# A change to a kernel

A Trainium2 kernel in raw Bass. Each change is traced through the code before it is run; then its result is given, and at the end why.

## The inputs

From the reference program:

~~~python
kernel_name = 'mk_xattn_ffn_d1_seqx_r4_3d6867'
~~~

The reference program's inputs, by name, type and shape:

~~~text
x: float32 [8, 512, 256]
ctx_1024: float32 [8, 512, 256]
L0_xattn_w_sim: float32 [768]
L0_xattn_b_sim: float32 [1]
L0_xattn_W_qv: float32 [1024, 256]
L0_xattn_b_qv: float32 [256]
L0_ffn_ln_g: float32 [256]
L0_ffn_ln_b: float32 [256]
L0_ffn_Wq: float32 [256, 1024]
L0_ffn_Wk: float32 [256, 1024]
L0_ffn_Wv: float32 [256, 1024]
L0_ffn_q_scale: float32 [16, 1, 64]
L0_ffn_k_scale: float32 [16, 1, 64]
L0_ffn_Wo: float32 [1024, 256]
L0_ffn_gate_w: float32 [256, 8]
L0_ffn_gate_b: float32 [8]
L0_ffn_w1: float32 [8, 256, 1024]
L0_ffn_b1: float32 [8, 1024]
L0_ffn_w2: float32 [8, 1024, 256]
L0_ffn_b2: float32 [8, 256]
~~~

## The kernel

This version passes the check below. Parts that the changes do not touch are left out, as marked.

~~~python
from contextlib import ExitStack
import concourse.bass as bass
from concourse import mybir
f32 = mybir.dt.float32
f32r = mybir.dt.float32r
bf16 = mybir.dt.bfloat16
ALU = mybir.AluOpType
ACT = mybir.ActivationFunctionType
AX = mybir.AxisListType
P = 128
CHUNKS, ROWS, D = 8, 512, 256
TT = ROWS // P
KT = D // P
HEADS, DH = 16, 64
PAIRS = HEADS // 2
E, FF = 8, 1024
EPS = 1e-5
QK_SCALE = 10.0
# ... lines 19 to 24 stand in the diff
    with ctx:
        rows = ctx.enter_context(nc.sbuf_tensor("param_rows", [N_COLS, P], f32))
        cols_ps = ctx.enter_context(nc.psum_tensor("psum_columns", [P, 512], f32))
        sem = lambda name: ctx.enter_context(nc.semaphore(name))
# ... lines 29 to 31 left out
        block = ctx.enter_context(nc.Block())
        @block.sync
        def _(sp):
            for at, src, n in ((COL_WSIM, w_sim, 6), (COL_G, ln_g, 2), (COL_B, ln_b, 2)):
                sp.dma_start(rows[at:at + n, :], src.rearrange("(r p) -> r p", p=P)).then_inc(rows_loaded, 16)
            for at, src in ((COL_QS, q_scale), (COL_KS, k_scale)):
                sp.dma_start(rows[at:at + PAIRS, :], src.rearrange("(r h) a d -> r (h a d)", h=2)).then_inc(rows_loaded, 16)
            sp.dma_start(rows[COL_B1:N_COLS, :], b1.rearrange("e (f p) -> (e f) p", p=P)).then_inc(rows_loaded, 16)
        @block.gpsimd
        def _(pool):
            nc.gpsimd.memset(ident[:, :], 0.0).then_inc(ident_zero, 1)
            nc.gpsimd.memset(ones[:, :], 1.0).then_inc(consts_done, 1)
            nc.gpsimd.memset(neg_half[:, :], -0.5).then_inc(consts_done, 1)
            nc.gpsimd.memset(T["mask"][:, :], 0.0).then_inc(ident_zero, 1)
            pool.wait_ge(ident_zero, 2)
            nc.gpsimd.affine_select(out=T["mask"][:, :], in_=T["mask"][:, :], compare_op=ALU.is_ge, fill=MASKED,
                                    base=0, pattern=[[-1, P]], channel_multiplier=1).then_inc(ident_done, 1)
            nc.gpsimd.affine_select(out=ident[:, :], in_=ident[:, :], compare_op=ALU.not_equal, fill=1.0,
                                    base=0, pattern=[[-1, P]], channel_multiplier=1).then_inc(ident_done, 1)
        @block.scalar
        def _(act):
            act.dma_start(T["gate_w"][:, :, :], gate_w.rearrange("(k p) e -> p k e", p=P)).then_inc(gate_loaded, 16)
            act.dma_start(T["gate_b"][:, :], gate_b.unsqueeze(0)).then_inc(gate_loaded, 16)
            act.wait_ge(gate_loaded, 32)
        @block.tensor
        def _(pe):
            pe.wait_ge(rows_loaded, 96)
            pe.wait_ge(ident_done, 2)
            nc.tensor.transpose(cols_ps[:, 0:N_COLS], rows[:, :], ident[0:N_COLS, 0:N_COLS]).then_inc(cols_ready, 1)
        @block.vector
        def _(dve):
            dve.wait_ge(cols_ready, 1)
            nc.vector.tensor_copy(columns[:, :], cols_ps[:, 0:N_COLS]).then_inc(cols_done, 1)
            dve.wait_ge(cols_done, 1)
            nc.vector.scalar_tensor_tensor(out=T["qk_scale"][:, :], in0=columns[:, COL_QS:COL_QS + PAIRS],
                                           scalar=QK_SCALE, in1=columns[:, COL_KS:COL_KS + PAIRS],
                                           op0=ALU.mult, op1=ALU.mult).then_inc(cols_done, 1)
            dve.wait_ge(ident_done, 2)
            nc.vector.tensor_copy(T["ident_b"][:, :], ident[:, :]).then_inc(cols_done, 1)
            dve.wait_ge(consts_done, 2)
def cross_attention_phase(nc, T, x, context, W_qv, b_qv, b_sim, Wq, Wk, Wv, Wo, x1_dram):
    ident, ones, neg_half, columns = T["ident"], T["ones"], T["neg_half"], T["columns"]
    hT_all, self_raw = T["hT_all"], T["self_raw"]
    ctx = ExitStack()
    with ctx:
        sb = lambda name, shape, dt=f32: ctx.enter_context(nc.sbuf_tensor(name, shape, dt))
        pair = lambda name, shape: (sb(name + "_hi", shape, f32r), sb(name + "_lo", shape, f32r))
        sem = lambda name: ctx.enter_context(nc.semaphore(name))
# ... lines 80 to 129 left out
        cx_loaded, w_loaded, qkv_loaded = sem("cx_loaded"), sem("wqv_loaded"), sem("qkv_loaded")
# ... lines 131 to 146 left out
            sem, ("hc_ready", "binv_done", "hc_done", "wmix_done", "wmix_hi", "wmix_split"))
        x1_ready, x1_done, x1_stats, x1_mv, x1_var, x1_rstd, h_done, hT_ready, hT_done, x1_stored = map(
            sem, ("x1_ready", "x1_done", "x1_stats", "x1_mv", "x1_var", "x1_rstd", "h_done", "hT_ready", "hT_done", "x1_stored"))
# ... lines 150 to 156 stand in the diff
            step(CHUNKS - 2, CHUNKS - 1, None, 0)
            step(CHUNKS - 1, None, None, 1)
        @block.sync
        def _(sp):
            def load(q):
                sp.wait_ge(enc_done, q)
                sp.wait_ge(xb_done, q)
                sp.dma_start(xr[:, :, :], x[bass.ds(q, 1), :, :].rearrange("c (t p) d -> p (c t) d", p=P)).then_inc(x_loaded, 16)
# ... lines 165 to 171 stand in the diff
            def prepare(q):
                pool.wait_ge(enc_var, q + 1)
                nc.gpsimd.tensor_tensor(rstd[:, :], veps[:, :], neg_half[:, 0:TT], ALU.pow).then_inc(enc_rstd, 1)
            def with_bias(q, odd, first):
                pool.wait_ge(x_loaded, q * 16 + 16)
                if not first:
                    pool.wait_ge(x1_done, q * 4 - 4)
                nc.gpsimd.tensor_tensor(xb[odd][:, :, :], xr[:, :, :],
                                        bqv_rows[:, :].unsqueeze(1).to_broadcast([P, TT, D]), ALU.add).then_inc(xb_done, 1)
            def step(m, n, q, odd):
                if n is not None:
                    pool.wait_ge(cx_hi, n + 1)
                    nc.gpsimd.tensor_tensor(cx_s[1][:, :, :], cx[:, :, :], cx_s[0][:, :, :].bitcast(f32),
                                            ALU.subtract).then_inc(cx_split, 1)
                if m is not None:
                    for k in range(KT):
                        pool.wait_ge(prod_hi, m * 2 + (k + 1))
                        nc.gpsimd.tensor_tensor(prod_s[1][:, k, :], prod[:, k, :], prod_s[0][:, k, :].bitcast(f32),
                                                ALU.subtract).then_inc(prod_split, 1)
                if q is not None:
                    prepare(q)
                if m is not None:
                    pool.wait_ge(x1_var, m + 1)
                    nc.gpsimd.tensor_tensor(rstd1[:, :], veps1[:, :], neg_half[:, 0:TT], ALU.pow).then_inc(x1_rstd, 1)
                    pool.dma_start(x1_dram[bass.ds(m, 1), :, :, :].rearrange("c t p d -> p (c t) d"),
                                   x1[:, :, :]).then_inc(x1_stored, 16)
                if q is not None:
                    with_bias(q, odd, m is None)
            prepare(0)
            pool.wait_ge(bias_loaded, 32)
            with_bias(0, 0, True)
            steps(nc.gpsimd, step)
            pool.wait_ge(x1_stored, 16 * CHUNKS)
        @block.scalar
        def _(act):
# ... lines 207 to 217 left out
            def step(m, n, q, odd):
# ... lines 219 to 271 left out
        def _(dve):
# ... lines 273 to 300 left out
            def step(m, n, q, odd):
# ... lines 302 to 377 left out
                if n is not None:
# ... lines 379 to 390 left out
                    for t in range(TT):
                        dve.wait_ge(pT_hi, n * 4 + (t + 1))
                        here = slice(t * P, (t + 1) * P)
# ... lines 394 to 413 left out
        def _(pe):
# ... lines 415 to 424 left out
            def features(m, t, odd):
                pe.wait_ge(x1_done, m * 4 + max(t - 1, 0))
                here = slice(t * P, (t + 1) * P)
# ... lines 428 to 432 left out
            def step(m, n, q, odd):
# ... lines 434 to 445 left out
                if m is not None:
# ... lines 447 to 449 left out
                    for k in range(KT):
                        cols = slice(k * P, (k + 1) * P)
                        products(HQ[:, k, :], range(TT), lambda a, j: cx_s[a][:, j, cols],
                                 lambda b, j: probT_s[b][:, j, :]).then_inc(hq_ready, 1)
                if n is not None:
# ... lines 455 to 457 left out
                    for t in range(TT):
# ... lines 459 to 462 left out
                        here = slice(t * P, (t + 1) * P)
# ... lines 464 to 481 left out
                if n is not None:
                    pe.wait_ge(mcol_done, n + 1)
                    nc.tensor.transpose(BATT[0:1, 8:8 + P], mcol[:, :], ident[:, :]).then_inc(mcolT_ready, 1)
# ... lines 485 to 507 left out
                if m is not None:
                    pe.wait_ge(h_done, m + 1)
                    pe.wait_ge(pT_split, m * 4 + 8 if n is not None else m * 4 + 4)
# ... lines 511 to 517 stand in the diff
    PC = 2 * DH
    U = 2 * TT
    BLOCKS = 13
    CU, CO, CT = PAIRS * U, PAIRS * 2, PAIRS * TT
    order = [(hh, t) for hh in range(2) for t in reversed(range(TT))]
    ctx = ExitStack()
    with ctx:
        sb = lambda name, shape, dt=f32: ctx.enter_context(nc.sbuf_tensor(name, shape, dt))
        split = lambda name, shape: (sb(name + "_hi", shape, f32r), sb(name + "_lo", shape, f32r))
        sem = lambda name: ctx.enter_context(nc.semaphore(name))
        with nc.sbuf_tensor("spare", [P, PAIRS, ROWS], f32) as spare:
# ... lines 529 to 534 stand in the diff
        qT_s = [split(f"qT_s{i}", [P, ROWS]) for i in range(2)]
        kT_s = [split(f"kT_s{i}", [P, ROWS]) for i in range(2)]
# ... lines 537 to 539 left out
        prob = sb("prob_b", [P, 2, ROWS])
        probT_s = [split(f"pT_s{i}", [P, BLOCKS, P]) for i in range(2)]
        scaled = sb("scaled", [P, ROWS])
# ... lines 543 to 548 left out
        g_exp = sb("g_exp", [P, TT, E])
        A = ctx.enter_context(nc.psum_tensor("psum_project", [P, 3, 512], f32))
# ... lines 551 to 556 stand in the diff
            sem, ("proj_ready", "qk_copied", "v_hi", "v_split", "sq_done", "ssq_sum", "ssq_done", "norm_pow", "k_done"))
        (qT_ready, qT_hi, qT_split, kT_ready, kT_hi, kT_split) = map(
# ... lines 559 to 561 left out
        (rinv_done, rinv_wide, rinv_kept, o_ready, o_scaled, o_hi, o_split, wo_ready, wo_copied) = map(
            sem, ("brinv_done", "rinv_wide", "rinv_kept", "o_ready", "o_scaled", "o_hi", "o_split", "wo_ready", "wo_copied"))
# ... lines 564 to 568 left out
        block = ctx.enter_context(nc.Block())
        def pairs(engine, begin, pair, finish, after):
            def chunk(c, more):
                g0 = c * PAIRS if isinstance(c, int) else engine.snap(c * PAIRS)
                pair(c, g0, 0, 0, True, False, True, True)
                with engine.Fori(0, 2) as i:
                    for step in (1, 2):
                        p = engine.snap(i * 2 + step)
                        pair(c, engine.snap(g0 + p), p, step % 2, False, False, True, True)
                for p in range(5, PAIRS):
                    fresh = p == PAIRS - 1
                    pair(c, plus(engine, g0, p), p, p % 2, False, fresh, more or not fresh, p < PAIRS - 2)
                finish(c, more)
            begin()
            chunk(0, True)
            with engine.Fori(1, CHUNKS - 1) as c:
                chunk(c, True)
            chunk(CHUNKS - 1, False)
            after(CHUNKS - 1)
        def plus(engine, g, n):
            return g + n if isinstance(g, int) else engine.snap(g + n)
# ... lines 590 to 595 stand in the diff
                if t == 0:
                    past(pool, exp_done, g * U - U)
                    past(pool, o_split, heads_split)
                pool.wait_ge(ssq_done, g * TT + (t + 1))
                nc.gpsimd.tensor_tensor(rnorm[odd][:, t, :, :], ssq[:, t, :, :],
                                        neg_half[:, 0:4].rearrange("p (a h) -> p a h", h=2), ALU.pow).then_inc(norm_pow, 1)
            def v_low(g, odd):
                pool.wait_ge(v_hi, g + 1)
                nc.gpsimd.tensor_tensor(v_s[odd][1][:, :, :], qkv[:, :, 2, :], v_s[odd][0][:, :, :].bitcast(f32),
                                        ALU.subtract).then_inc(v_split, 1)
            def attn_low(g, p, hh):
                pool.wait_ge(o_hi, g * 2 + (hh + 1))
                rows = slice(hh * DH, (hh + 1) * DH)
                nc.gpsimd.tensor_tensor(attnT_s[1][rows, bass.ds(p, 1), :], scaled[rows, :].unsqueeze(1),
                                        attnT_s[0][rows, bass.ds(p, 1), :].bitcast(f32), ALU.subtract).then_inc(o_split, 1)
            def begin():
                for t in range(TT):
                    powers(0, t, 0, 0)
                v_low(0, 0)
            def pair(c, g, p, odd, start, fresh, more, ahead):
                nxt = plus(pool, g, 1)
                if fresh:
                    pool.wait_ge(o_split, g * 2 - 1)
                    attn_low(g - 1, p - 1, 1)
                if more:
                    for t in range(TT):
                        powers(nxt, t, 1 - odd, g * 2 if start or fresh else g * 2 - 1)
                    v_low(nxt, 1 - odd)
                    pool.wait_ge(v_split, g + 2)
                if not start and not fresh:
                    attn_low(g - 1, p - 1, 1)
                past(pool, o_split, g * 2)
                attn_low(g, p, 0)
            def finish(c, more):
                pool.wait_ge(o_split, c * CO + CO)
                pool.wait_ge(n_var, c + 1)
                nc.gpsimd.tensor_tensor(rstd[:, :], veps[:, :], neg_half[:, 0:TT], ALU.pow).then_inc(n_rstd, 1)
            pairs(nc.gpsimd, begin, pair, finish, lambda c: None)
        @block.scalar
        def _(act):
            def split_h(c):
                past(act, proj_ready, c * CT)
                nc.scalar.activation(h_s[0][:, :, :], hT_all[:, bass.ds(c, 1), :, :].rearrange("p c k n -> p (c k) n"),
                                     ACT.Copy).then_inc(h_hi, 1)
            def from_projection(g, t):
# ... lines 641 to 644 left out
                act.wait_ge(proj_ready, g * TT + (t + 1))
                nc.scalar.activation(qkv[:, t, :, :], A[:, t % 3, 0:3 * PC].rearrange("p (a n) -> p a n", a=3), ACT.Copy).then_inc(qk_copied, 1)
# ... lines 647 to 649 left out
            def v_high(g, odd):
                past(act, o_ready, g * 2 - 2)
                act.wait_ge(qk_copied, g * TT + TT)
                nc.scalar.activation(v_s[odd][0][:, :, :], qkv[:, :, 2, :], ACT.Copy).then_inc(v_hi, 1)
            def q_high(g, p, odd):
                act.wait_ge(qT_ready, g + 1)
                past(act, s_ready, g * U - U)
                nc.scalar.activation(qT_s[odd][0][:, :], A[:, 1, :], ACT.Copy, scale=qk_scale[:, bass.ds(p, 1)]).then_inc(qT_hi, 1)
            def k_high(g, odd):
                act.wait_ge(kT_ready, g + 1)
                nc.scalar.activation(kT_s[odd][0][:, :], A[:, 2, :], ACT.Copy).then_inc(kT_hi, 1)
            def exponentials(g, u, odd):
                hh, t = order[u]
                past(act, pT_ready, g * U + (u - 1))
                act.wait_ge(nmax_done, g * U + (u + 1))
                n = (t + 1) * P
                nc.scalar.activation(prob[:, u % 2, 0:n], S[:, u % 2, 0:n], ACT.Exp, bias=nrowmax[:, u:u + 1],
                                     scale=rnorm[odd][:, t, 0, hh:hh + 1], accum_out=rowsum[:, u:u + 1]).then_inc(exp_done, 1)
            def probT_high(g, u):
                hh, t = order[u]
                if t == TT - 1:
                    past(act, o_ready, g * 2 + (hh - 1))
                act.wait_ge(pT_ready, g * U + (u + 1))
# ... lines 673 to 679 stand in the diff
            def attn_high(c, g, p, hh):
                past(act, wo_ready, c * TT)
                act.wait_ge(o_scaled, g * 2 + (hh + 1))
                rows = slice(hh * DH, (hh + 1) * DH)
                nc.scalar.activation(attnT_s[0][rows, bass.ds(p, 1), :], scaled[rows, :].unsqueeze(1), ACT.Copy).then_inc(o_hi, 1)
            def output_transposed(c, k):
                act.wait_ge(n_ready, c * KT + (k + 1))
                nc.scalar.activation(hT_now[:, k, :], O[:, :], ACT.Identity, scale=columns[:, COL_G + k:COL_G + k + 1],
# ... lines 688 to 691 left out
            def begin():
                for p in range(PAIRS):
# ... lines 694 to 696 left out
                    ins.then_inc(w_hi, 1)
# ... lines 698 to 703 left out
                nc.scalar.activation(wo_s[0][:, :, :], wo_raw, ACT.Copy).then_inc(wo_hi, 1)
# ... lines 705 to 755 left out
        def _(dve):
# ... lines 757 to 768 left out
            def key_norms(g, t, odd):
                dve.wait_ge(norm_pow, g * TT + (t + 1))
                here = qkv[:, t, 1, :].rearrange("p (h d) -> p h d", d=DH)
# ... lines 772 to 779 left out
            def maximum(g, u, odd):
                hh, t = order[u]
# ... lines 782 to 786 left out
            def probT_low(g, u):
                hh, t = order[u]
# ... lines 789 to 791 left out
            def inverse(g, hh):
                dve.wait_ge(exp_done, g * U + (hh + 1) * TT)
                half = slice(hh * TT, (hh + 1) * TT)
# ... lines 795 to 870 left out
            def finish(c, more):
# ... lines 872 to 889 left out
                for t in range(TT):
                    here = spare[:, 0:2, t * P:(t + 1) * P]
# ... lines 892 to 899 left out
        def _(pe):
# ... lines 901 to 930 left out
            def logits(g, u, odd):
                hh, t = order[u]
# ... lines 933 to 941 left out
                nc.tensor.matmul(S[:, u % 2, t * P:n], ident_b[:, :], mask[:, :], start=False, stop=True,
                                 skip_group_check=True).then_inc(s_ready, 1)
# ... lines 944 to 980 left out
            def gates(c):
                pe.wait_ge(hT_done, c * KT + KT)
                for t in range(TT):
                    here = slice(t * P, (t + 1) * P)
# ... lines 985 to 1038 left out
            def finish(c, more):
# ... lines 1040 to 1047 left out
                pe.wait_ge(o_split, c * CO + (CO - 2))
                pe.wait_ge(rinv_kept, c * CO + CO)
                for t in range(TT):
# ... lines 1051 to 1053 left out
                    for i, (a, b, p) in enumerate(steps):
                        if t == 0 and i == len(steps) - len(THREE):
                            pe.wait_ge(o_split, c * CO + CO)
# ... lines 1057 to 1066 left out
def experts_phase(nc, T, ln_g, ln_b, w1, b2, w2, x1_dram, out):
    hT_all, gate_all, columns = T["hT_all"], T["gate_all"], T["columns"]
    ident, neg_half = T["ident"], T["neg_half"]
    moe_sum = hT_all[:, :, :, :].rearrange("p c k n -> p c (k n)").rearrange("p c (t d) -> p c t d", d=D)
    KT, FT = D // P, FF // P
    LAST = E - 1
    ctx = ExitStack()
# ... lines 1074 to 1092 stand in the diff
        veps = sb("veps2", [P, TT], f32)
        rstd = sb("rstd2", [P, TT], f32)
        H = ctx.enter_context(nc.psum_tensor("psum_hid", [P, 4, 512], f32))
        O = ctx.enter_context(nc.psum_tensor("psum_out", [P, 4, 2, D], f32))
        w_loaded = sem("w_loaded")
        b2_loaded = sem("b2_loaded")
        norm_loaded = sem("norm_loaded")
        w_hi_done = sem("w_hi_done")
# ... lines 1101 to 1106 stand in the diff
        sum_begun = sem("sum_begun")
        hid_ready = sem("hid_ready")
        gelu_done = sem("gelu_done")
# ... lines 1110 to 1112 left out
        sum_done = sem("sum_done")
        x1_loaded = sem("x1_loaded")
        stats_done = sem("stats_done")
# ... lines 1116 to 1121 stand in the diff
        block = ctx.enter_context(nc.Block())
        def experts(engine, run):
            run(0, 0, True, False)
            with engine.Fori(0, (E - 2) // 2) as i:
# ... lines 1126 to 1148 stand in the diff
                    sp.wait_ge(x1_loaded, 16 * c)
                else:
                    sp.wait_ge(w_split, 8 * E)
                sp.dma_start(x1c[:, :, :], x1_dram[c, :, :, :].rearrange("t p d -> p t d")).then_inc(x1_loaded, 16)
                sp.wait_ge(y_done, c + 1)
                sp.dma_start(out[c, :, :].rearrange("(t p) d -> p t d", p=P), moe_sum[:, c, :, :]).then_inc(stored, 16)
            sp.wait_ge(stored, 16 * CHUNKS)
        @block.gpsimd
        def _(pool):
# ... lines 1158 to 1176 stand in the diff
                    if not first or f >= 2:
# ... lines 1178 to 1188 stand in the diff
            def split_weights(e, odd, i):
                cols = bass.ds(i * 512, 512)
                nc.vector.tensor_copy(w_hi[odd][:, cols], w_raw[:, cols]).then_inc(w_hi_done, 1)
# ... lines 1192 to 1210 stand in the diff
                dve.wait_ge(hid_hi_done, base + (f + 1))
                nc.vector.tensor_tensor(hid_lo[:, f % 4, :], hid[:, f % 2, :], hid_hi[:, f % 4, :].bitcast(f32),
                                        ALU.subtract).then_inc(hid_split, 1)
            def slot_free(base, f, begun):
                if begun or f >= 4:
# ... lines 1216 to 1221 stand in the diff
                for t in range(TT):
                    ins = nc.vector.scalar_tensor_tensor(
                        out=moe_sum[:, bass.ds(c, 1), t, :], in0=O[:, bass.ds(half + t // 2, 1), t % 2, :],
# ... lines 1225 to 1231 stand in the diff
                ins.then_inc(stats_done, 1)
                dve.wait_ge(stats_done, c + 1)
                for t in range(TT):
                    ins = nc.vector.bn_aggr(mv[:, t, :], bn[:, t, :])
# ... lines 1236 to 1258 stand in the diff
                        split_hidden(base, f)
                        if f == 1:
# ... lines 1261 to 1282 stand in the diff
                at = k * FF + f * P
                return (w_hi, w_lo)[half][odd][:, at:at + P]
            def weights2(odd, half, f):
                at = W1_COLS + f * D
                return (w_hi, w_lo)[half][odd][:, at:at + D]
            def up(odd, c, f, base):
# ... lines 1289 to 1291 left out
                for i, (a, b, k) in enumerate(steps):
                    ins = nc.tensor.matmul(H[:, f % 4, :], weights1(odd, a, k, f),
                                           (h_hi, h_lo)[b][:, bass.ds(c, 1), k, :],
                                           start=i == 0, stop=i == len(steps) - 1)
                ins.then_inc(hid_ready, 1)
            def down(odd, f, n):
                pe.wait_ge(hid_split, n * FT + (f + 1))
                half = n % 2 * 2
                for t in range(TT):
                    for i, (a, b) in enumerate(((0, 0), (1, 0), (0, 1))):
                        tokens = (hid_hi, hid_lo)[a][:, f % 4, t * P:(t + 1) * P]
                        ins = nc.tensor.matmul(O[:, bass.ds(half + t // 2, 1), t % 2, :], tokens, weights2(odd, b, f),
# ... lines 1304 to 1349 stand in the diff
                     gate_w, gate_b, w1, b1, w2, b2, out):
    x1_dram = nc.dram_tensor("x1_kept", (CHUNKS, TT, P, D), f32, kind="Internal").ap()
    with ExitStack() as ctx:
        T = {}
        for name, shape, dt in (("hT_all", [P, CHUNKS, KT, ROWS], f32), ("gate_all", [P, CHUNKS, TT, E], f32),
                                ("columns", [P, N_COLS], f32), ("ident", [P, P], f32), ("ident_b", [P, P], bf16),
                                ("mask", [P, P], bf16), ("ones", [P, P], f32), ("neg_half", [P, 8], f32),
                                ("qk_scale", [P, PAIRS], f32), ("gate_w", [P, KT, E], f32), ("gate_b", [1, E], f32)):
            T[name] = ctx.enter_context(nc.sbuf_tensor(name, shape, dt))
        setup_phase(nc, T, w_sim, ln_g, ln_b, q_scale, k_scale, gate_w, gate_b, b1)
# ... lines 1360 to 1366 stand in the diff
        'L0_ffn_gate_w', 'L0_ffn_gate_b', 'L0_ffn_w1', 'L0_ffn_b1', 'L0_ffn_w2', 'L0_ffn_b2']
_OUTS = [((8, 512, 256), 'float32')]
# ... lines 1369 to 1386 left out
~~~

## The check

Each version is built for the chip and then run in the instruction-level simulator with its race detector on. The run must end, and the outputs must be finite and agree with the reference within bounds. A version can fail by a data race, a semaphore race, a deadlock, NaN or inf, wrong values, a read of memory that it has not written, or a refusal by the build. The simulator fills memory that was never written with NaN and refuses most reads of bytes that still belong to an earlier tile.

## Change 1, to the kernel above

~~~diff
--- before.py
+++ after.py
@@ -19,6 +19,11 @@
 MASKED = -1e30
 COL_WSIM, COL_G, COL_B, COL_QS, COL_KS, COL_B1 = 0, 6, 8, 10, 18, 26
 N_COLS = COL_B1 + E * FF // P
+def load_expert(queue, w_raw, w1, w2, e, loaded):
+    queue.dma_start(w_raw[:, 0:KT * FF].rearrange("p (k f) -> p k f", k=KT),
+                    w1[bass.ds(e, 1), :, :].rearrange("e (k p) f -> p (e k) f", p=P)).then_inc(loaded, 16)
+    queue.dma_start(w_raw[:, KT * FF:].rearrange("p (k f) -> p k f", k=FF // P),
+                    w2[bass.ds(e, 1), :, :].rearrange("e (k p) f -> p (e k) f", p=P)).then_inc(loaded, 16)
 def setup_phase(nc, T, w_sim, ln_g, ln_b, q_scale, k_scale, gate_w, gate_b, b1):
     ident, ones, neg_half, columns = T["ident"], T["ones"], T["neg_half"], T["columns"]
     ctx = ExitStack()
@@ -150,7 +155,9 @@
         block = ctx.enter_context(nc.Block())
         def steps(engine, step):
             step(None, 0, 1, 1)
-            with engine.Fori(0, (CHUNKS - 2) // 2) as i:
+            step(0, 1, 2, 0)
+            step(1, 2, 3, 1)
+            with engine.Fori(1, (CHUNKS - 2) // 2) as i:
                 for odd in range(2):
                     m = engine.snap(i * 2 + odd)
                     step(m, m + 1, m + 2, odd)
@@ -165,7 +172,8 @@
                 sp.wait_ge(cxT_ready, q * 2)
                 sp.wait_ge(cx_split, q)
                 sp.dma_start(cx[:, :, :], context[bass.ds(q, 1), :, :].rearrange("c (t p) d -> p (c t) d", p=P)).then_inc(cx_loaded, 16)
-            with sp.Fori(0, CHUNKS) as q:
+            load(0)
+            with sp.Fori(1, CHUNKS) as q:
                 load(q)
         @block.gpsimd
         def _(pool):
@@ -511,7 +519,7 @@
                     for k in range(KT):
                         transposes(k, [h[:, t, k * P:(k + 1) * P] for t in range(TT)]).then_inc(hT_ready, 1)
             steps(nc.tensor, step)
-def self_attention_phase(nc, T):
+def self_attention_phase(nc, T, w1, w2):
     ident, ident_b, mask, ones = T["ident"], T["ident_b"], T["mask"], T["ones"]
     neg_half, columns, qk_scale = T["neg_half"], T["columns"], T["qk_scale"]
     hT_all, gate_all, self_raw = T["hT_all"], T["gate_all"], T["self_raw"]
@@ -529,6 +537,8 @@
             pass
         attnT_s = split("attnT_s", [P, PAIRS, ROWS])
         hT_now = spare[:, 2:2 + KT, :]
+        with nc.sbuf_tensor("w_raw_early", [P, KT * FF + FF // P * D], f32) as w_raw_early:
+            T["w_raw_early"] = w_raw_early
         wqkv_s = split("wqkv_s", [P, KT, PAIRS, 3, PC])
         wo_s = split("wo_s", [P, PAIRS, D])
         h_s = split("hT_s", [P, KT, ROWS])
@@ -551,6 +561,7 @@
         S = ctx.enter_context(nc.psum_tensor("psum_logits", [P, 2, 512], f32))
         PT = ctx.enter_context(nc.psum_tensor("psum_probT", [P, 2, 512], f32))
         O = ctx.enter_context(nc.psum_tensor("psum_attn", [P, 512], f32))
+        expert_loaded = sem("expert_loaded")
         (w_hi, w_split, wo_hi, wo_split, h_hi, h_split) = map(
             sem, ("sw_hi", "sw_split", "wo_hi", "wo_split", "bh_hi", "bh_split"))
         (proj_ready, qk_copied, v_hi, v_split, sq_done, ssq_sum, ssq_done, norm_pow, k_done) = map(
@@ -590,6 +601,11 @@
         def past(engine, semaphore, count):
             if not (isinstance(count, int) and count <= 0):
                 engine.wait_ge(semaphore, count)
+        @block.sync
+        def _(sp):
+            sp.wait_ge(proj_ready, CHUNKS * CT)
+            load_expert(sp, w_raw_early, w1, w2, 0, expert_loaded)
+            sp.wait_ge(expert_loaded, 32)
         @block.gpsimd
         def _(pool):
             def powers(g, t, odd, heads_split):
@@ -673,7 +689,7 @@
                 nc.scalar.activation(probT_s[hh][0][:, t:4 * t + 1:3, :], PT[:, u % 2, 0:(t + 1) * P]
                                      .rearrange("p (j i) -> p j i", i=P), ACT.Copy).then_inc(pT_hi, 1)
             def keep_inverses(g, hh):
-                past(act, o_split, g * 2 + (hh - 1))
+                past(act, o_split, g * 2 + (1 if hh else -1))
                 act.wait_ge(rinv_wide, g * 2 + (hh + 1))
                 rows = slice(hh * DH, (hh + 1) * DH)
                 nc.scalar.activation(scaled[rows, :], A[rows, 0, :], ACT.Copy).then_inc(rinv_kept, 1)
@@ -1074,19 +1090,21 @@
     with ctx:
         sb = lambda name, shape, dt: ctx.enter_context(nc.sbuf_tensor(name, shape, dt))
         sem = lambda name: ctx.enter_context(nc.semaphore(name))
-        h_hi = sb("h2T_hi", [P, CHUNKS, KT, ROWS], f32r)
-        h_lo = sb("h2T_lo", [P, CHUNKS, KT, ROWS], f32r)
+        w_first = T["w_raw_early"]
         W1_COLS = KT * FF
         W_COLS = W1_COLS + FT * D
         w_hi = [sb(f"w_hi{i}", [P, W_COLS], f32r) for i in range(2)]
+        w_raw = sb("w_raw", [P, W_COLS], f32)
         w_lo = [sb(f"w_lo{i}", [P, W_COLS], f32r) for i in range(2)]
-        w_raw = sb("w_raw", [P, W_COLS], f32)
+        h_hi = sb("h2T_hi", [P, CHUNKS, KT, ROWS], f32r)
+        h_lo = sb("h2T_lo", [P, CHUNKS, KT, ROWS], f32r)
         g_rows, b_rows = sb("g_rows", [P, D], f32), sb("b_rows", [P, D], f32)
         b2_sb = sb("b2_sb", [E, D], f32)
         hid = sb("hid", [P, 2, ROWS], f32)
         hid_hi = sb("hid_hi", [P, 4, ROWS], f32r)
         hid_lo = sb("hid_lo", [P, 4, ROWS], f32r)
-        gT = hid[0:E, :, :]
+        g_now = sb("g_now", [P, TT, E], f32)
+        gT = sb("gT", [E, TT, P], f32)
         x1c = w_raw[:, 0:TT * D].rearrange("p (t d) -> p t d", d=D)
         bn = sb("bn2", [P, TT, 6], f32)
         mv = sb("mv2", [P, TT, 2], f32)
@@ -1101,6 +1119,7 @@
         w_split = sem("w_split")
         h_hi_done = sem("h_hi_done")
         h_split = sem("h_split")
+        g_copied = sem("g_copied")
         gT_ready = sem("gT_ready")
         gT_copied = sem("gT_copied")
         bias_ready = sem("bias_ready")
@@ -1116,6 +1135,7 @@
         mv_done = sem("mv_done")
         var_done = sem("var_done")
         rstd_done = sem("rstd_done")
+        norm_done = sem("norm_done")
         norm_step = sem("norm_step")
         y_done = sem("y_done")
         stored = sem("stored")
@@ -1126,23 +1146,28 @@
                 for step in (1, 2):
                     run(engine.snap(i * 2 + step), step % 2, False, False)
             run(LAST, LAST % 2, False, True)
+        def scale_and_add(engine, ops, c):
+            here = moe_sum[:, c, :, :]
+            engine.wait_ge(norm_done, c + 1)
+            engine.wait_ge(norm_loaded, 32)
+            ops.tensor_tensor(here, here, g_rows[:, :].unsqueeze(1).to_broadcast([P, TT, D]), ALU.mult).then_inc(norm_step, 1)
+            engine.wait_ge(norm_step, 2 * c + 1)
+            ops.tensor_tensor(here, here, b_rows[:, :].unsqueeze(1).to_broadcast([P, TT, D]), ALU.add).then_inc(norm_step, 1)
+            engine.wait_ge(norm_step, 2 * c + 2)
+            engine.wait_ge(x1_loaded, 16 * (c + 1))
+            ops.tensor_tensor(here, here, x1c[:, :, :], ALU.add).then_inc(y_done, 1)
+        def out_half(n):
+            return n % 2 * 2
         def cell(e, c):
             return e * CHUNKS + c
         @block.sync
         def _(sp):
-            def load_weights(e, first):
-                if not first:
-                    sp.wait_ge(w_split, 8 * e)
-                sp.dma_start(w_raw[:, 0:W1_COLS].rearrange("p (k f) -> p k f", k=KT),
-                             w1[bass.ds(e, 1), :, :].rearrange("e (k p) f -> p (e k) f", p=P)).then_inc(w_loaded, 16)
-                sp.dma_start(w_raw[:, W1_COLS:W_COLS].rearrange("p (k f) -> p k f", k=FT),
-                             w2[bass.ds(e, 1), :, :].rearrange("e (k p) f -> p (e k) f", p=P)).then_inc(w_loaded, 16)
-            load_weights(0, True)
             sp.dma_start(b2_sb[:, :], b2).then_inc(b2_loaded, 16)
             sp.dma_start(g_rows[:, :], ln_g.unsqueeze(0).to_broadcast([P, D])).then_inc(norm_loaded, 16)
             sp.dma_start(b_rows[:, :], ln_b.unsqueeze(0).to_broadcast([P, D])).then_inc(norm_loaded, 16)
             with sp.Fori(1, E) as e:
-                load_weights(e, False)
+                sp.wait_ge(w_split, 8 * e)
+                load_expert(sp, w_raw, w1, w2, e, w_loaded)
             for c in range(CHUNKS):
                 if c:
                     sp.wait_ge(y_done, c)
@@ -1158,19 +1183,28 @@
             for c in range(CHUNKS):
                 pool.wait_ge(var_done, c + 1)
                 nc.gpsimd.tensor_tensor(rstd[:, :], veps[:, :], neg_half[:, 0:TT], ALU.pow).then_inc(rstd_done, 1)
+                if c < CHUNKS - 1:
+                    scale_and_add(pool, nc.gpsimd, c)
         @block.scalar
         def _(act):
-            act.wait_ge(w_loaded, 32)
+            def tokens_high(c):
+                nc.scalar.activation(h_hi[:, bass.ds(c, 1), :, :], hT_all[:, bass.ds(c, 1), :, :], ACT.Copy).then_inc(h_hi_done, 1)
+                if not (isinstance(c, int) and c == 0):
+                    act.wait_ge(gT_ready, c)
+                nc.scalar.activation(g_now[:, :, :], gate_all[:, bass.ds(c, 1), :, :].rearrange("p c t e -> p (c t) e"),
+                                     ACT.Copy).then_inc(g_copied, 1)
+            def gates_copied(c):
+                if not (isinstance(c, int) and c == 0):
+                    act.wait_ge(bias_ready, c)
+                act.wait_ge(gT_ready, c + 1)
+                nc.scalar.activation(gT[:, :, :], O[0:E, bass.ds(out_half(c), 1), :, :].rearrange("p o a d -> p (o a d)")
+                                     .rearrange("p (t n) -> p t n", t=TT), ACT.Copy).then_inc(gT_copied, 1)
+            tokens_high(0)
+            gates_copied(0)
             for i in range(8):
-                nc.scalar.activation(w_hi[0][:, i * 512:(i + 1) * 512], w_raw[:, i * 512:(i + 1) * 512],
+                nc.scalar.activation(w_hi[0][:, i * 512:(i + 1) * 512], w_first[:, i * 512:(i + 1) * 512],
                                      ACT.Copy).then_inc(w_hi_done, 1)
-            for c in range(CHUNKS):
-                nc.scalar.activation(h_hi[:, c, :, :], hT_all[:, c, :, :], ACT.Copy).then_inc(h_hi_done, 1)
-                act.wait_ge(gT_ready, c + 1)
-                if c >= 2:
-                    act.wait_ge(bias_ready, c - 1)
-                nc.scalar.activation(gT[:, c % 2, :], H[0:E, c % 4, :], ACT.Copy).then_inc(gT_copied, 1)
-            def gelus(e, c, first):
+            def gelus(e, c, first, ahead=False):
                 base = act.snap(cell(e, c) * FT)
                 for f in range(FT):
                     act.wait_ge(hid_ready, base + (f + 1))
@@ -1178,11 +1212,19 @@
                         act.wait_ge(hid_split, base + (f - 1))
                     nc.scalar.activation(hid[:, f % 2, :], H[:, f % 4, :], ACT.Gelu_apprx_tanh,
                                          bias=columns[:, bass.ds(e * FT + (COL_B1 + f), 1)]).then_inc(gelu_done, 1)
+                    if ahead and f == 0:
+                        tokens_high(act.snap(c + 1))
+                    if ahead and f == 3:
+                        gates_copied(act.snap(c + 1))
             def run(e, odd, first, last):
                 if first:
-                    gelus(0, 0, True)
-                with nc.scalar.Fori(int(first), CHUNKS) as c:
-                    gelus(e, c, False)
+                    gelus(0, 0, True, True)
+                    with nc.scalar.Fori(1, CHUNKS - 1) as c:
+                        gelus(e, c, False, True)
+                    gelus(e, CHUNKS - 1, False)
+                else:
+                    with nc.scalar.Fori(0, CHUNKS) as c:
+                        gelus(e, c, False)
             experts(nc.scalar, run)
         @block.vector
         def _(dve):
@@ -1192,19 +1234,22 @@
                 dve.wait_ge(w_hi_done, e * 8 + i + 1)
                 nc.vector.tensor_tensor(w_lo[odd][:, cols], w_raw[:, cols], w_hi[odd][:, cols].bitcast(f32),
                                         ALU.subtract).then_inc(w_split, 1)
+            def tokens_low(c):
+                dve.wait_ge(h_hi_done, c + 1)
+                nc.vector.tensor_tensor(h_lo[:, bass.ds(c, 1), :, :], hT_all[:, bass.ds(c, 1), :, :],
+                                        h_hi[:, bass.ds(c, 1), :, :].bitcast(f32), ALU.subtract).then_inc(h_split, 1)
+            def begin_sum(c):
+                dve.wait_ge(h_split, c + 1)
+                dve.wait_ge(bias_ready, c + 1)
+                nc.vector.tensor_copy(moe_sum[:, bass.ds(c, 1), :, :].rearrange("p c (a t) d -> p (c a) t d", a=2),
+                                      O[:, bass.ds(out_half(c), 2), :, :]).then_inc(sum_begun, 1)
+            tokens_low(0)
+            begin_sum(0)
             for i in range(8):
                 dve.wait_ge(w_hi_done, i + 1)
                 cols = slice(i * 512, (i + 1) * 512)
-                nc.vector.tensor_tensor(w_lo[0][:, cols], w_raw[:, cols], w_hi[0][:, cols].bitcast(f32),
+                nc.vector.tensor_tensor(w_lo[0][:, cols], w_first[:, cols], w_hi[0][:, cols].bitcast(f32),
                                         ALU.subtract).then_inc(w_split, 1)
-            for c in range(CHUNKS):
-                dve.wait_ge(h_hi_done, c + 1)
-                nc.vector.tensor_tensor(h_lo[:, c, :, :], hT_all[:, c, :, :], h_hi[:, c, :, :].bitcast(f32),
-                                        ALU.subtract).then_inc(h_split, 1)
-                dve.wait_ge(bias_ready, c + 1)
-                dve.wait_ge(h_split, c + 1)
-                nc.vector.tensor_copy(moe_sum[:, c, :, :], O[:, c % 2 * 2:c % 2 * 2 + 2, :, :]
-                                      .rearrange("p a b d -> p (a b) d")).then_inc(sum_begun, 1)
             def split_hidden(base, f):
                 dve.wait_ge(gelu_done, base + (f + 1))
                 nc.vector.tensor_copy(hid_hi[:, f % 4, :], hid[:, f % 2, :]).then_inc(hid_hi_done, 1)
@@ -1216,6 +1261,8 @@
                     dve.wait_ge(out_used, base + (f - 3))
             def add_chunk(e, c, n, first):
                 dve.wait_ge(out_used, (n + 1) * FT)
+                if first:
+                    dve.wait_ge(sum_begun, n + 1)
                 if not first:
                     dve.wait_ge(sum_done, n - (CHUNKS - 1))
                 half = n % 2 * 2
@@ -1225,7 +1272,7 @@
                         scalar=gate_all[:, bass.ds(c, 1), t, bass.ds(e, 1)].rearrange("p a b -> p (a b)"),
                         in1=moe_sum[:, bass.ds(c, 1), t, :], op0=ALU.mult, op1=ALU.add)
                 ins.then_inc(sum_done, 1)
-            def final_norm(c):
+            def final_stats(c):
                 dve.wait_ge(sum_done, cell(LAST, c) + 1)
                 for t in range(TT):
                     ins = nc.vector.bn_stats(bn[:, t, :], moe_sum[:, c, t, :])
@@ -1236,23 +1283,14 @@
                 ins.then_inc(mv_done, 1)
                 dve.wait_ge(mv_done, c + 1)
                 nc.vector.tensor_scalar_add(veps[:, :], mv[:, :, 1], EPS).then_inc(var_done, 1)
+            def final_norm(c):
                 dve.wait_ge(rstd_done, c + 1)
                 for t in range(TT):
                     ins = nc.vector.tensor_scalar(moe_sum[:, c, t, :], moe_sum[:, c, t, :], mv[:, t, 0:1], rstd[:, t:t + 1],
                                                   ALU.subtract, ALU.mult)
-                ins.then_inc(norm_step, 1)
-                dve.wait_ge(norm_step, 3 * c + 1)
-                dve.wait_ge(norm_loaded, 32)
-                nc.vector.tensor_tensor(moe_sum[:, c, :, :], moe_sum[:, c, :, :], g_rows[:, :].unsqueeze(1).to_broadcast([P, TT, D]),
-                                        ALU.mult).then_inc(norm_step, 1)
-                dve.wait_ge(norm_step, 3 * c + 2)
-                nc.vector.tensor_tensor(moe_sum[:, c, :, :], moe_sum[:, c, :, :], b_rows[:, :].unsqueeze(1).to_broadcast([P, TT, D]),
-                                        ALU.add).then_inc(norm_step, 1)
-                dve.wait_ge(norm_step, 3 * c + 3)
-                dve.wait_ge(x1_loaded, 16 * (c + 1))
-                nc.vector.tensor_tensor(moe_sum[:, c, :, :], moe_sum[:, c, :, :], x1c[:, :, :], ALU.add).then_inc(y_done, 1)
+                ins.then_inc(norm_done, 1)
             def run(e, odd, first, last):
-                def chunk(c):
+                def chunk(c, ahead):
                     base = dve.snap(cell(e, c) * FT)
                     for f in range(FT):
                         slot_free(base, f, True)
@@ -1261,22 +1299,36 @@
                             add_chunk(e, c - 1, dve.snap(cell(e, c - 1)), first)
                         if f == 4 and not last:
                             split_weights(e + 1, 1 - odd, c)
-                        if f == 4 and last:
+                        if f == 3 and last:
+                            final_stats(c - 1)
+                        if f == 5 and last:
                             final_norm(c - 1)
+                        if ahead and f == 2:
+                            tokens_low(dve.snap(c + 1))
+                        if ahead and f == 5:
+                            begin_sum(dve.snap(c + 1))
                 for f in range(FT):
                     slot_free(cell(e, 0) * FT, f, not first)
                     split_hidden(cell(e, 0) * FT, f)
+                    if first and f == 2:
+                        tokens_low(1)
+                    if first and f == 5:
+                        begin_sum(1)
                 if last:
                     for c in range(1, CHUNKS):
-                        chunk(c)
+                        chunk(c, False)
                 else:
-                    dve.wait_ge(w_loaded, e * 32 + 64)
+                    dve.wait_ge(w_loaded, e * 32 + 32)
                     split_weights(e + 1, 1 - odd, 0)
-                    with nc.vector.Fori(1, CHUNKS) as c:
-                        chunk(c)
+                    with nc.vector.Fori(1, CHUNKS - first) as c:
+                        chunk(c, first)
+                    if first:
+                        chunk(CHUNKS - 1, False)
                 add_chunk(e, CHUNKS - 1, cell(e, CHUNKS - 1), first)
             experts(nc.vector, run)
+            final_stats(CHUNKS - 1)
             final_norm(CHUNKS - 1)
+            scale_and_add(dve, nc.vector, CHUNKS - 1)
         @block.tensor
         def _(pe):
             def weights1(odd, half, k, f):
@@ -1304,46 +1356,63 @@
                                                start=f == 0 and i == 0 and t % 2 == 0,
                                                stop=f == FT - 1 and i == 2, skip_group_check=True)
                 ins.then_inc(out_used, 1)
+            def gates_transposed(half):
+                for t in range(TT):
+                    ins = nc.tensor.transpose(O[0:E, half, t // 2, t % 2 * P:(t % 2 + 1) * P], g_now[:, t, :], ident[:, :])
+                ins.then_inc(gT_ready, 1)
+            def biases(half):
+                for t in range(TT):
+                    ins = nc.tensor.matmul(O[:, half + t // 2, t % 2, :], gT[:, t, :], b2_sb[:, :],
+                                           start=t % 2 == 0, stop=True, skip_group_check=True)
+                ins.then_inc(bias_ready, 1)
+            pe.wait_ge(g_copied, 1)
+            gates_transposed(0)
             pe.wait_ge(b2_loaded, 16)
-            for c in range(CHUNKS):
-                if c >= 4:
-                    pe.wait_ge(gT_copied, c - 3)
-                for t in range(TT):
-                    ins = nc.tensor.transpose(H[0:E, c % 4, t * P:(t + 1) * P], gate_all[:, c, t, :], ident[:, :])
-                ins.then_inc(gT_ready, 1)
-                pe.wait_ge(gT_copied, c + 1)
-                if c >= 2:
-                    pe.wait_ge(sum_begun, c - 1)
-                for t in range(TT):
-                    ins = nc.tensor.matmul(O[:, c % 2 * 2 + t // 2, t % 2, :], gT[:, c % 2, t * P:(t + 1) * P],
-                                           b2_sb[:, :], start=t % 2 == 0, stop=True, skip_group_check=True)
-                ins.then_inc(bias_ready, 1)
-            pe.wait_ge(w_split, 8)
-            pe.wait_ge(h_split, 2)
-            pe.wait_ge(sum_begun, CHUNKS)
+            pe.wait_ge(gT_copied, 1)
+            biases(0)
+            pe.wait_ge(w_split, 4)
+            pe.wait_ge(h_split, 1)
             up(0, 0, 0, None)
             up(0, 0, 1, None)
+            pe.wait_ge(w_split, 8)
             def run(e, odd, first, last):
-                def chunk(c, closing, begun):
+                def chunk(c, closing, begun, half_after=None):
                     n = pe.snap(cell(e, c))
                     base = pe.snap(n * FT)
                     for f in range(FT):
                         if f < FT - 2:
                             up(odd, c, f + 2, base if begun or f + 2 >= 4 else None)
                         elif not closing:
+                            if first and f == FT - 2:
+                                pe.wait_ge(h_split, c + 2)
                             up(odd, c + 1, f + 2 - FT, base + FT)
                         elif not last:
                             if f == FT - 2:
                                 pe.wait_ge(w_split, e * 8 + 16)
                             up(1 - odd, 0, f + 2 - FT, base + FT)
-                        if f == 0 and begun:
+                        if f == 0 and begun and not first:
                             pe.wait_ge(sum_done, n - 1)
+                        if f == 0 and first:
+                            pe.wait_ge(sum_begun, c + 1)
+                        if first and not closing and f == 2:
+                            pe.wait_ge(g_copied, c + 2)
+                            if begun:
+                                pe.wait_ge(sum_done, c)
+                        if first and not closing and f == 4:
+                            pe.wait_ge(gT_copied, c + 2)
                         down(odd, f, n)
+                        if first and not closing and f == 2:
+                            gates_transposed(half_after)
+                        if first and not closing and f == 4:
+                            biases(half_after)
                 if first:
-                    chunk(0, False, False)
-                    pe.wait_ge(h_split, CHUNKS)
-                with nc.tensor.Fori(int(first), CHUNKS - 1) as c:
-                    chunk(c, False, True)
+                    chunk(0, False, False, out_half(1))
+                    with nc.tensor.Fori(0, (CHUNKS - 2) // 2) as i:
+                        for step in (1, 2):
+                            chunk(pe.snap(i * 2 + step), False, True, out_half(step + 1))
+                else:
+                    with nc.tensor.Fori(0, CHUNKS - 1) as c:
+                        chunk(c, False, True)
                 chunk(CHUNKS - 1, True, True)
             experts(nc.tensor, run)
 def xattn_ffn_kernel(nc, x, context, w_sim, b_sim, W_qv, b_qv, ln_g, ln_b, Wq, Wk, Wv, q_scale, k_scale, Wo,
@@ -1360,7 +1429,7 @@
         with nc.sbuf_tensor("self_raw", [P, 3 * KT + 2, HEADS * DH], f32) as self_raw:
             T["self_raw"] = self_raw
             cross_attention_phase(nc, T, x, context, W_qv, b_qv, b_sim, Wq, Wk, Wv, Wo, x1_dram)
-        self_attention_phase(nc, T)
+        self_attention_phase(nc, T, w1, w2)
         experts_phase(nc, T, ln_g, ln_b, w1, b2, w2, x1_dram, out)
 _INS = ['x', 'ctx_1024', 'L0_xattn_w_sim', 'L0_xattn_b_sim', 'L0_xattn_W_qv', 'L0_xattn_b_qv', 'L0_ffn_ln_g',
         'L0_ffn_ln_b', 'L0_ffn_Wq', 'L0_ffn_Wk', 'L0_ffn_Wv', 'L0_ffn_q_scale', 'L0_ffn_k_scale', 'L0_ffn_Wo',
~~~

### Trace

1. Hunks in order.
- `load_expert`: two DMAs, +16 each.
- Cross-attention `steps`: peels `step(0,1,2,0)` and `step(1,2,3,1)`; the loop starts at 1.
- Sync `load(0)` peeled.
- `self_attention_phase` takes w1, w2.
- `w_raw_early` [P, 4096] f32 is allocated and freed at once, its handle kept in `T`.
- Semaphore `expert_loaded`.
- New sync block: waits `proj_ready` 256, loads expert 0.
- `keep_inverses`: `o_split` wait for hh=1 goes from 2g to 2g+1.
- Experts allocations reordered; `g_now` and `gT` are new.
- Semaphores `g_copied`, `norm_done`.
- `scale_and_add`, `out_half`; sync loads experts 1..7 only.
- Pool runs `scale_and_add` for c<7; ACT gains `tokens_high` and `gates_copied`, reads `w_first`.
- DVE: `tokens_low`, `begin_sum`, `final_stats`/`final_norm`, `w_loaded` count.
- PE: `gates_transposed` and `biases` into `O`, new waits.
- Call site.

2. Peeling. Old trip i=0 ran m=0 and m=1 as `step(0,1,2,0)`, `step(1,2,3,1)`. The peel is the same, and Fori(1,3) covers m=2..5. `load(0)` waits on values of 0. Counts are unchanged.

3. `keep_inverses(g,1)` now needs `o_split` ≥ 2g+1. Pool's increments run in the order (g,0)→2g+1, (g,1)→2g+2. So 2g+1 is `attn_low(g,p,0)`, which needs `o_hi` 2g+1 from `attn_high(..,0)`. Is there a cycle? There is if ACT issues `keep_inverses(g,1)` before `attn_high(c,g,p,0)`. That order is in left-out lines. The wait is stronger than before, so no data race is added.

4. Address of `w_raw_early`. Let B be the end of `T`. `spare` (16 KiB) is freed, so `attnT_s` hi/lo takes B+0..32 KiB. `w_raw_early` takes B+32..48 and is freed. `wqkv_s` hi is 2·8·3·128·4 = 24 KiB, at B+32..56. The DMA therefore overwrites `wqkv_s` hi. CT = 32, so `proj_ready` ≥ 256 is the last projection of chunk 7, and those matmuls are the natural readers of `wqkv_s`. The projection code is left out. The block's `sp.wait_ge(expert_loaded, 32)` holds until both DMAs land.

5. Does the experts phase overwrite `w_first`? In the new order `w_hi0` is 0..16, `w_hi1` 16..32, `w_raw` 32..48, `w_lo` 48..80, `h_hi` 80..112, `h_lo` 112..144. `w_first` coincides with `w_raw`. The next writer of `w_raw` is expert 1's load, behind `sp.wait_ge(w_split, 8 * e)` = 8. The eighth `w_split` is the last DVE read of `w_first`, which itself waits on `w_hi_done` 8 from ACT's last read. Could the read be refused as another tile's bytes? The DMA wrote them under the name `w_raw_early`, and `w_first` is that handle. `spare` is likewise used after its `with` closes. No write under another name falls between.

6. Space. `gT` is 2 KiB and `g_now` 128 bytes. The total is not formed here; growth is small.

7. `w_loaded`. Expert e+1 is load number e+1, giving 32(e+1) = `e * 32 + 32`. For e=0 that is 32, for e=6 it is 224. The next load waits on `w_split` 8(e+2), so no later DMA fills the count.

8. `g_now`. ACT writes it for c after `gT_ready` ≥ c, the transposes of c−1. PE reads it after `g_copied` ≥ 1, then c+2 for chunk c+1. Both directions hold.

9. `gT`. `gates_copied(c)` waits on `bias_ready` c (last reader) and `gT_ready` c+1. PE waits on `gT_copied` c+2 before `biases(half_after)`. The source `O[0:E, half]` is one bank, 512 columns, laid out t·128 by `t // 2, t % 2 * P`, which matches. Fp32 transposes of [128,8] give [8,128] in PSUM. `act.snap(c + 1)` at c=0 is the same form as `act.snap(cell(e, c) * FT)` on an integer.

10. `O` banks. Chunk n accumulates into half n%2·2. `half_after` is `out_half(1)`=2 for c=0, then `out_half(2)`=0 for c=1,3,5 and `out_half(3)`=2 for c=2,4,6, always the other half.
- c=0: banks 2,3 are unused so far. `down` f=0 into banks 0,1 waits on `sum_begun` 1, after `begin_sum(0)` read them.
- c=3: the transposes write bank 0 after `sum_done` ≥ 3, the end of `add_chunk` for chunk 2's read of banks 0,1. Biases follow `gT_copied` 5. `begin_sum(4)` waits on `bias_ready` 5. Chunk 4's `down` f=0 waits on `sum_begun` 5.
- c=7: closing, only `sum_begun` 8.
Dropping `sum_done` n−1 for expert 0 is covered: chunk c−1 waited on `sum_done` c−1 at f=2, which is the same value. Expert 1 chunk 0 waits on `sum_done` 7. According to the Trainium skill, "PSUM — Partial Sum Buffer", a start flag clears written-bits only in its own bank. Banks 2,3 are started while 0,1 accumulate, so nothing is cleared there. In `biases`, t=1 without start writes columns 256..511, whose bits t=0 cleared, so the transposed gates are overwritten rather than added to.

11. `moe_sum` aliases `hT_all`. `begin_sum(c)` waits on `h_split` c+1, which follows `h_hi_done` c+1. Both readers of chunk c are done. `add_chunk` with `first` waits on `sum_begun` n+1. PE waits on `h_split` c+2 before `up(odd, c+1, …)`. `w_split` 4 covers columns 0..2047, all of w1, and 8 comes before any `down`.

12. Cycles in expert 0, chunk c. ACT's `gates_copied` after gelu 3 needs PE past `down` 2. That needs `hid_split` 3 (DVE f=2, gelu 2), `g_copied` (after gelu 0) and `sum_done` c (DVE f=1, `out_used` of c−1). PE f=4 needs `gT_copied` and `hid_split` 5; gelu 4 follows the copy. DVE `begin_sum` after f=5 needs the biases of PE f=4, which need `gT_copied` and `hid_split` 5. DVE's `slot_free` at f=5 needs `out_used` base+2. At start, `begin_sum(0)` needs `biases(0)`, which needs `gT_copied` 1 and b2. Every wait is reachable. `CHUNKS - first` is 7, and chunk 7 is peeled; eight increments are made on each semaphore.

13. Final norm. Pool writes `rstd` for c+1 after `var_done` c+2. Is DVE's read of `rstd` in `final_norm(c)` ordered? DVE's `final_stats(c+1)` follows it in queue order, and Pool's `scale_and_add(c)` waited on `norm_done` c+1 first. For `mv`: `bn_aggr` for c+1 rewrites it on the same engine, with many self-waits between (`hid_hi_done`, `stats_done`) on later DVE instructions. `veps` is rewritten after DVE's `rstd_done` wait. Closed.

14. `norm_step` now has two producers. Pool gives 1..14 for c=0..6; DVE runs c=7 and waits on 15, then 16. What orders DVE's increments after Pool's? In `scale_and_add` DVE waits on `norm_done` 8 and `norm_loaded` 32, then multiplies with `.then_inc(norm_step, 1)`. `norm_done` is DVE's own. The last Pool signal DVE saw is `rstd_done` 8. In Pool's loop, rstd for c=7 is issued after `scale_and_add(pool, …, 6)`, which includes `engine.wait_ge(norm_step, 14)` and the `x1_loaded` wait. So `rstd_done` 8 implies `norm_step` = 14 and Pool's waits on it are past. DVE's increment is the only one that can give 15. The suspected semaphore race closes on `dve.wait_ge(rstd_done, c + 1)`.

15. `y_done` and `x1c`. DVE's add for c=7 waits on `x1_loaded` 128. That DMA is issued after `sp.wait_ge(y_done, 7)`, Pool's last increment, so DVE's is the eighth. Pool's chained in-place operations each wait on their predecessor, and all operands are in SBUF. Pool's `x1_loaded` 16(c+1) needs `y_done` c, its own earlier increment.

16. Weighing. No printed line gives a certain fault. The riskiest new access is the early DMA over `wqkv_s` and the later read through the freed handle. It is closed by `sp.wait_ge(proj_ready, CHUNKS * CT)`, by the allocation order that puts `w_raw` at B+32 KiB, and by `sp.wait_ge(w_split, 8 * e)`. Remaining exposure lies in left-out projection lines and in register use of the added snaps. The forecast is a pass.

Verdict before the run: it passes the check (chance of passing: 62 in 100).

### Result

The version passed the check.

## Why change 1 passed

A near version read memory that it had not written, or went out of bounds:

~~~text
RuntimeError: Attempt to read data for sbuf tensor w_raw (id: 121) accessed memory that's potentially conflicting with
  - w_raw_early (line 540, 
~~~

From that version to this one (the hunks that bear on the fault; 3 others are left out):

~~~diff
--- before.py
+++ after.py
@@ -539,5 +539,5 @@
         hT_now = spare[:, 2:2 + KT, :]
         with nc.sbuf_tensor("w_raw_early", [P, KT * FF + FF // P * D], f32) as w_raw_early:
-            pass
+            T["w_raw_early"] = w_raw_early
         wqkv_s = split("wqkv_s", [P, KT, PAIRS, 3, PC])
         wo_s = split("wo_s", [P, PAIRS, D])
@@ -1091,4 +1091,5 @@
         sb = lambda name, shape, dt: ctx.enter_context(nc.sbuf_tensor(name, shape, dt))
         sem = lambda name: ctx.enter_context(nc.semaphore(name))
+        w_first = T["w_raw_early"]
         W1_COLS = KT * FF
         W_COLS = W1_COLS + FT * D
@@ -1202,5 +1203,5 @@
             gates_copied(0)
             for i in range(8):
-                nc.scalar.activation(w_hi[0][:, i * 512:(i + 1) * 512], w_raw[:, i * 512:(i + 1) * 512],
+                nc.scalar.activation(w_hi[0][:, i * 512:(i + 1) * 512], w_first[:, i * 512:(i + 1) * 512],
                                      ACT.Copy).then_inc(w_hi_done, 1)
             def gelus(e, c, first, ahead=False):
@@ -1248,5 +1249,5 @@
                 dve.wait_ge(w_hi_done, i + 1)
                 cols = slice(i * 512, (i + 1) * 512)
-                nc.vector.tensor_tensor(w_lo[0][:, cols], w_raw[:, cols], w_hi[0][:, cols].bitcast(f32),
+                nc.vector.tensor_tensor(w_lo[0][:, cols], w_first[:, cols], w_hi[0][:, cols].bitcast(f32),
                                         ALU.subtract).then_inc(w_split, 1)
             def split_hidden(base, f):
~~~

The fragile place is expert 0's weights. They are loaded one phase early into `w_raw_early`, a tensor whose `with` closes at once, and read in the experts phase. The rule comes from the message and the check: the simulator refuses most reads of bytes that still belong to another tile.

In the near version, ACT's copy into `w_hi[0]` and DVE's subtract into `w_lo[0]` read `w_raw[:, …]`. Only `load_expert(sp, w_raw_early, …)` had filled those bytes with expert 0's weights. The first DMA under the name `w_raw` is expert 1's, behind `sp.wait_ge(w_split, 8 * e)`. The message names that pair, a read of `w_raw` conflicting with `w_raw_early`. It does not name the instruction; ACT's first copy is likely, since DVE waits on `w_hi_done` first.

Here `T["w_raw_early"] = w_raw_early` and `w_first = T["w_raw_early"]` make both readers use the name that was written. `sp.wait_ge(expert_loaded, 32)` covers the two DMAs of 16. `w_split` 8 holds expert 1's load until the eight slices of 512 columns are read.

The reordered allocation puts `w_raw` after two 16 KiB tensors, at the offset of `w_raw_early` after `attnT_s` (32 KiB). The refused read would therefore likely have found the right bytes on a chip; not run.

The trace in hindsight. Step 5 decided it: it asked under which name the bytes were written, found `w_first` to be that handle, and closed the overwrite with `w_split` 8. Step 3 is false in one part: Pool issues no `attn_low` with hh=1 for the last pair of a chunk, so it makes 15 of the 16 `o_split` increments per chunk, and the sixteenth must come from left-out lines. Its conclusion that 2g+1 is `attn_low(g, p, 0)` stands, by `past(pool, o_split, g * 2)`.

Steps 3 and 4 rested on left-out lines, the ACT issue order and the projection's reads of `wqkv_s`. Step 5 assumed that a block's end orders the next phase, and its offsets assume in-order allocation; the message supports the overlap of `w_raw` with `w_raw_early`. Step 6 formed no total, and step 9's integer `snap` rested on likeness to existing code. The result settles, for the simulator, the `keep_inverses` cycle, the early DMA over `wqkv_s`, space and registers.

To carry over. When a load is moved into an earlier phase under a new tensor name, check that the first reads use that same handle, not a later tensor that lies on the same bytes. Then check that a wait keeps the next writer of those bytes behind the last such read.
